# A change to a kernel

A Trainium2 kernel in raw Bass. Each change is traced through the code before it is run; then its result is given, and at the end why.

## The inputs

The reference program's inputs, by name, type and shape:

~~~text
x: float32 [32, 256, 128]
adj: float32 [32, 256, 256]
L0_gnn_w_se: float32 [3, 128]
L0_gnn_b_se: float32 [3]
L0_gnn_conv1_w: float32 [128, 128, 1]
L0_gnn_bn1_g: float32 [128]
L0_gnn_bn1_b: float32 [128]
L0_gnn_bn1_m: float32 [128]
L0_gnn_bn1_v: float32 [128]
L0_gnn_conv2_w: float32 [128, 128, 17]
L0_gnn_bn2_g: float32 [128]
L0_gnn_bn2_b: float32 [128]
L0_gnn_bn2_m: float32 [128]
L0_gnn_bn2_v: float32 [128]
L0_gnn_w_msg: float32 [128, 128]
L0_gnn_b_msg: float32 [128]
L0_gnn_w_ih: float32 [384, 256]
L0_gnn_b_ih: float32 [384]
L0_gnn_w_hh: float32 [384, 128]
L0_gnn_b_hh: float32 [384]
L0_ffn_gate_w: float32 [128, 16]
L0_ffn_gate_b: float32 [16]
L0_ffn_w1: float32 [16, 128, 256]
L0_ffn_w2: float32 [16, 128, 256]
L0_ffn_w3: float32 [16, 256, 128]
L1_gnn_W_t: float32 [128, 128]
L1_gnn_b_t: float32 [128]
L1_gnn_W_h: float32 [128, 128]
L1_gnn_theta: float32 [128, 128]
L1_ffn_gate_w: float32 [128, 8]
L1_ffn_gate_b: float32 [8]
L1_ffn_w1: float32 [8, 128, 512]
L1_ffn_b1: float32 [8, 512]
L1_ffn_w2: float32 [8, 512, 128]
L1_ffn_b2: float32 [8, 128]
L2_gnn_W_rel: float32 [128, 128]
L2_gnn_b_rel: float32 [128]
L2_gnn_W_root: float32 [128, 128]
L2_gnn_ln_gamma: float32 [128]
L2_gnn_ln_beta: float32 [128]
L2_ffn_W_fx: float32 [512, 128]
L2_ffn_b_fx: float32 [512]
L2_ffn_W_x: float32 [512, 128]
L2_ffn_b_x: float32 [512]
L2_ffn_W_slice: float32 [64, 64]
L2_ffn_b_slice: float32 [64]
L2_ffn_temperature: float32 [1, 8, 1, 1]
L2_ffn_hy_in_w: float32 [1168, 512]
L2_ffn_hy_conv_w: float32 [640, 3]
L2_ffn_hy_conv_b: float32 [640]
L2_ffn_hy_dt_bias: float32 [8]
L2_ffn_hy_A_log: float32 [8]
L2_ffn_hy_D: float32 [8]
L2_ffn_hy_fcD_w: float32 [8, 512]
L2_ffn_hy_norm_w: float32 [512]
L2_ffn_hy_out_w: float32 [512, 512]
L2_ffn_out_w: float32 [128, 512]
L2_ffn_out_b: float32 [128]
L3_gnn_Wq: float32 [128, 128]
L3_gnn_Wk: float32 [128, 128]
L3_gnn_Wv: float32 [128, 128]
L3_gnn_Wo: float32 [128, 128]
L3_gnn_bo: float32 [128]
L3_ffn_ln1_w: float32 [128]
L3_ffn_ln2_w: float32 [128]
L3_ffn_wq: float32 [128, 128]
L3_ffn_wk: float32 [64, 128]
L3_ffn_wv: float32 [64, 128]
L3_ffn_wo: float32 [128, 128]
L3_ffn_router_w: float32 [8, 128]
L3_ffn_w1: float32 [8, 341, 128]
L3_ffn_w2: float32 [8, 128, 341]
L3_ffn_w3: float32 [8, 341, 128]
~~~

## The kernel

This version passes the check below. Parts that the changes do not touch are left out, as marked.

~~~python
from contextlib import ExitStack
import numpy as np
import concourse.bass as bass
from concourse import mybir
F32 = mybir.dt.float32
I32 = mybir.dt.int32
U32 = mybir.dt.uint32
ALU = mybir.AluOpType
ACT = mybir.ActivationFunctionType
AX = mybir.AxisListType
ds = bass.ds
P = 128
D = 128
GRAPHS, NODES = 32, 256
TILES = GRAPHS * NODES // P
TURN = 512
TT = TURN // P
TURNS = GRAPHS * NODES // TURN
EPS = 1e-5
RMS_EPS = 1e-6
def every_turn(eng, body, count=TURNS):
# ... lines 22 to 32 left out
class Layout:
    def __init__(self, **fields):
        self.at, self.cols = {}, 0
        for name, (rows, cols) in fields.items():
            self.at[name] = (self.cols, rows, cols)
            self.cols += cols
    def view(self, region, name):
        c, rows, cols = self.at[name]
        return region[0:rows, c:c + cols]
    def pack(self, arrays):
        out = np.zeros((P, self.cols), np.float32)
        for name, (c, rows, cols) in self.at.items():
            out[0:rows, c:c + cols] = np.reshape(arrays[name], (rows, cols))
# ... lines 46 to 80 left out
        ins = v.tensor_scalar(h[:, k, :], c.src[:, t, :], c.rstd[:, ds(t, 1)], c.shift[:, ds(t, 1)],
                              ALU.mult, ALU.add)
# ... lines 83 to 85 left out
        ins = v.bn_stats(c.bn[:, k, :], c.xs[:, k, :])
# ... lines 87 to 92 left out
        ins = v.bn_aggr(c.mv[:, k, :], c.bn[:, k, :])
# ... lines 94 to 100 left out
def wait_past(eng, sem, value):
    if not isinstance(value, int) or value > 0:
        eng.wait_ge(sem, value)
def tiles4(ap):
    return ap.rearrange("p (k d) -> p k d", k=TT)
def phase_gnn0(nc, c):
# ... lines 107 to 112 left out
    with ExitStack() as ctx:
# ... lines 114 to 118 left out
        hT = [sb(f"hT{i}", [P, TURN]) for i in range(2)]
# ... lines 120 to 132 left out
        B = c.bank
        consts = sem("consts"); consts_pow = sem("consts_pow"); vlink0 = sem("vlink0")
        h_ready = sem("h_ready")
        hT_ps, hT_ready = sem("hT_ps"), sem("hT_ready")
# ... lines 137 to 149 left out
        with nc.Block() as block:
            @block.sync
            def _(sp):
                def load(t, par, first, last):
                    if not first and not (isinstance(t, int) and t == 1):
# ... lines 155 to 162 left out
            def _(v):
# ... lines 164 to 183 left out
                def turn(t, par, first, last):
# ... lines 185 to 208 left out
                    v.scalar_tensor_tensor(q[:], B[1][:], scale2, hT[par][:], ALU.mult, ALU.add).then_inc(xpre_ready, 1)
# ... lines 210 to 215 left out
                    v.scalar_tensor_tensor(outT[:], B[7][:], -1.0, hT[par][:], ALU.mult, ALU.add).then_inc(h_minus_n, 1)
# ... lines 217 to 222 left out
                residual(TURNS - 1)
            @block.scalar
            def _(a):
                def evac_hT(t, par):
                    a.wait_ge(hT_ps, t + 1)
                    a.activation(hT[par][:], B[0][:], ACT.Copy).then_inc(hT_ready, 1)
# ... lines 229 to 261 left out
            def _(pe):
                mm = pe.matmul
                def to_features(t):
                    pe.wait_ge(h_ready, t + 1)
                    for k in range(TT):
                        ins = pe.transpose(B[0][:, k * P:(k + 1) * P], h[:, k, :], c.ident[:])
                    ins.then_inc(hT_ps, 1)
                def to_tokens(t):
                    pe.wait_ge(outT_ready, t + 1)
                    for k in range(TT):
                        ins = pe.transpose(B[0][:, k * P:(k + 1) * P], outT[:, k * P:(k + 1) * P], c.ident[:])
                    ins.then_inc(out_ps, 1)
                to_features(0)
                def turn(t, par, first, last):
                    hTp = hT[par]
                    pe.wait_ge(hT_ready, t + 1)
# ... lines 278 to 330 left out
                to_tokens(TURNS - 1)
# ... lines 332 to 371 left out
def moe_router(nc, c, name, m, w, r):
    E, B = m.count, c.bank
    with ExitStack() as ctx:
# ... lines 375 to 379 left out
        hT = [sb(f"hT{i}", [P, TURN]) for i in range(2)]
        h_ready, hT_ps, hT_ready, logits_ps, logits_ready = (sem(n) for n in "h_ready hT_ps hT_ready logits_ps logits_ready".split())
        stored = [sem(f"stored{i}") for i in range(2)]
        with nc.Block() as block:
            @block.sync
            def _(sp):
# ... lines 386 to 389 left out
                for par in range(2):
                    sp.wait_ge(stored[par], 16 * TURNS // 2)
# ... lines 392 to 411 left out
            def _(a):
                def turn(t, par, first, last):
                    a.wait_ge(hT_ps, t + 1)
                    wait_past(a, logits_ps, t - 1)
                    if "ln2" in w:
                        a.activation(hT[par][:], B[par][:], ACT.Copy, scale=w["ln2"]).then_inc(hT_ready, 1)
                    else:
                        a.activation(hT[par][:], B[par][:], ACT.Copy).then_inc(hT_ready, 1)
                every_turn(a, turn)
            @block.tensor
            def _(pe):
                def to_features(t, par):
                    pe.wait_ge(h_ready, t + 1)
                    wait_past(pe, hT_ready, t - 1)
                    for k in range(TT):
                        ins = pe.transpose(B[par][:, k * P:(k + 1) * P], h[par][:, k, :], c.ident[:])
                    ins.then_inc(hT_ps, 1)
                to_features(0, 0)
                def turn(t, par, first, last):
                    if not last:
                        to_features(t + 1, 1 - par)
                    pe.wait_ge(hT_ready, t + 1)
                    wait_past(pe, logits_ready, t - 1)
                    for k in range(TT):
                        ins = pe.matmul(B[2 + par][:, k * E:(k + 1) * E], hT[par][:, k * P:(k + 1) * P], w["gate_w"],
# ... lines 437 to 440 left out
    E, B = m.count, c.bank
# ... lines 442 to 565 left out
def moe_inverse(nc, c, name, m, w, r):
    B = c.bank
    STEPS = TT * m.top
    with ExitStack() as ctx:
# ... lines 570 to 578 left out
        with nc.Block() as block:
            @block.vector
            def _(v):
# ... lines 582 to 592 left out
                v.wait_ge(used_ps, TURNS)
# ... lines 594 to 609 left out
def moe_experts(nc, c, name, m, w, r):
    E, NCH, B = m.count, m.chunks, c.bank
# ... lines 612 to 617 left out
    with ExitStack() as ctx:
# ... lines 619 to 645 left out
        def near_end(q):
            return isinstance(q, int) and q >= QUADS - 2
        with nc.Block() as block:
# ... lines 649 to 755 left out
            def _(pe):
                def to_features(q, par):
                    pe.wait_ge(gathered[par], 8 * Q * (q - par) + 16 * Q)
                    wait_past(pe, xT_ready, q)
                    for k in range(Q):
                        ins = pe.transpose(B[0][:, k * P:(k + 1) * P], rows_in[par][:, k, :], c.ident[:])
# ... lines 762 to 777 left out
                def transpose_hidden(q, par, k):
# ... lines 779 to 781 left out
                    for ch in range(NCH):
                        ins = pe.transpose(B[5][:, ch * P:(ch + 1) * P], hid[k][:, ch * P:(ch + 1) * P], c.ident[:])
# ... lines 784 to 810 left out
def moe_combine(nc, c, name, m, w, r):
    with ExitStack() as ctx:
# ... lines 813 to 822 left out
        with nc.Block() as block:
            @block.sync
            def _(sp):
                def load(t, par, first, last):
                    wait_past(sp, used, t - 1)
                    for k in range(m.top):
                        sp.dma_start(y[par][k][:], c.y_turns[k * TURNS + t]).then_inc(loaded[par], 16)
# ... lines 830 to 863 left out
def phase_gnn1(nc, c):
# ... lines 865 to 867 left out
    B = c.bank
    with ExitStack() as ctx:
# ... lines 870 to 874 left out
        hT = [sb(f"hT{i}", [P, TURN]) for i in range(2)]
# ... lines 876 to 885 left out
        h_ready, hT_ps, hT_ready = sem("h_ready"), sem("hT_ps"), sem("hT_ready")
# ... lines 887 to 891 left out
        elu_ready, x_sum, stats = sem("elu_ready"), sem("x_sum"), sem("stats")
        with nc.Block() as block:
# ... lines 894 to 910 left out
            def _(v):
# ... lines 912 to 926 left out
                def turn(t, par, first, last):
# ... lines 928 to 945 left out
                    then(v, v.tensor_tensor(c.xs[:], tiles4(B[7][:]), c.X[:, ds(t * TT, TT), :], ALU.add), x_sum, t + 1)
# ... lines 947 to 949 left out
            def _(a):
                def front(t, par):
                    a.wait_ge(hT_ps, t + 1)
                    a.activation(hT[par][:], B[0][:], ACT.Copy).then_inc(hT_ready, 1)
# ... lines 954 to 966 left out
            def _(pe):
                mm = pe.matmul
                def to_features(t):
                    pe.wait_ge(h_ready, t + 1)
                    wait_past(pe, hT_ready, t)
                    for k in range(TT):
                        ins = pe.transpose(B[0][:, k * P:(k + 1) * P], h[:, k, :], c.ident[:])
                    ins.then_inc(hT_ps, 1)
                def front(t, par):
# ... lines 976 to 984 left out
                    pe.wait_ge(hT_ready, t + 1)
                    for bank, weight, done, used in ((B[1], "theta", f_ps, f_ready), (B[2], "w_t", gate_ps, gpre_ready),
                                                     (B[3], "w_h", het_ps, het_ready)):
                        wait_past(pe, used, t)
                        for k in range(TT):
                            ins = mm(bank[:, k * P:(k + 1) * P], hT[par][:, k * P:(k + 1) * P], w[weight], start=True, stop=True)
# ... lines 991 to 1006 left out
def phase_gnn2(nc, c):
# ... lines 1008 to 1010 left out
    B = c.bank
    def wide(ap):
        return ap[:, None, :].broadcast_to([P, TT, D])
    with ExitStack() as ctx:
# ... lines 1015 to 1021 left out
        hT = [sb(f"hT{i}", [P, TURN]) for i in range(2)]
# ... lines 1023 to 1029 left out
        hT_ps, hT_ready, agg_ps, agg_ready = sem("hT_ps"), sem("hT_ready"), sem("agg_ps"), sem("agg_ready")
        conv_ps, tail, x_sum, stats = sem("conv_ps"), sem("tail"), sem("x_sum"), sem("stats")
        with nc.Block() as block:
# ... lines 1033 to 1053 left out
            def _(v):
# ... lines 1055 to 1072 left out
                def turn(t, par, first, last):
# ... lines 1074 to 1079 left out
                    then(v, v.tensor_tensor(c.xs[:], conv, c.X[:, ds(t * TT, TT), :], ALU.add), x_sum, t + 1)
# ... lines 1081 to 1083 left out
            def _(a):
                def turn(t, par, first, last):
                    a.wait_ge(hT_ps, t + 1)
                    a.activation(hT[par][:], B[0][:], ACT.Copy).then_inc(hT_ready, 1)
# ... lines 1088 to 1091 left out
            def _(pe):
                mm = pe.matmul
                def turn(t, par, first, last):
                    pe.wait_ge(h_ready, t + 1)
                    wait_past(pe, hT_ready, t)
                    for k in range(TT):
                        ins = pe.transpose(B[0][:, k * P:(k + 1) * P], h[par][:, k, :], c.ident[:])
# ... lines 1099 to 1106 left out
                    wait_past(pe, x_sum, t - 1)
                    pe.wait_ge(hT_ready, t + 1)
                    pe.wait_ge(agg_ready, t + 1)
                    for k in range(TT):
                        mm(B[2 + par][:, k * P:(k + 1) * P], aggT[:, k * P:(k + 1) * P], w["w_rel"], start=True, stop=False)
                        ins = mm(B[2 + par][:, k * P:(k + 1) * P], hT[par][:, k * P:(k + 1) * P], w["w_root"], start=False, stop=True)
# ... lines 1113 to 1116 left out
KC = IN2 // P
# ... lines 1118 to 1124 left out
def phase_ffn2(nc, c):
# ... lines 1126 to 1135 left out
    B = c.bank
# ... lines 1137 to 1141 left out
    with ExitStack() as ctx:
# ... lines 1143 to 1146 left out
        h, hT, xmT = sb("h", [P, TT, D]), sb("hT", [P, TURN]), sb("xmT", [P, KC, TURN])
# ... lines 1148 to 1171 left out
        (setup, a_exp, h_ready, hT_ps, hT_ready, fx_ps, fx_ready, xm_ps, xm_ready, lg_ps, soft, weights, lg_ready, lg_exp,
# ... lines 1173 to 1176 left out
         otT_ready, pm_ps, pm_ready, swT_ps, swT_ready, fin_ps, x_sum, x_done, stats) = (sem(n) for n in (
             "setup a_exp h_ready hT_ps hT_ready fx_ps fx_ready xm_ps xm_ready lg_ps soft weights lg_ready lg_exp "
# ... lines 1179 to 1182 left out
             "otT_ready pm_ps pm_ready swT_ps swT_ready fin_ps x_sum x_done stats").split())
        with nc.Block() as block:
# ... lines 1185 to 1200 left out
            def _(v):
# ... lines 1202 to 1245 left out
                def residual(t):
                    v.wait_ge(fin_ps, t + 1)
                    then(v, v.tensor_tensor(c.xs[:], tiles4(B[4][:]), c.X[:, ds(t * TT, TT), :], ALU.add), x_sum, t + 1)
# ... lines 1249 to 1269 left out
                def turn(t, par, first, last):
# ... lines 1271 to 1346 left out
                    if not (isinstance(t, int) and t >= TURNS - 2):
# ... lines 1348 to 1352 left out
                residual(TURNS - 1)
            @block.scalar
            def _(a):
                a.activation(neg_a[:], w["a_log"], ACT.Exp).then_inc(a_exp, 1)
                def evac_hT(t):
                    a.wait_ge(hT_ps, t + 1)
                    a.activation(hT[:], B[0][:], ACT.Copy).then_inc(hT_ready, 1)
# ... lines 1360 to 1439 left out
                tail_y(TURNS - 1)
                tail_o(TURNS - 1)
                tail_p(TURNS - 1)
            @block.tensor
            def _(pe):
                mm = pe.matmul
                def to_features(t):
                    pe.wait_ge(h_ready, t + 1)
                    wait_past(pe, swT_ready, t * TT - TT)
                    for k in range(TT):
                        ins = pe.transpose(B[0][:, k * P:(k + 1) * P], h[:, k, :], c.ident[:])
                    ins.then_inc(hT_ps, 1)
                def fx_piece(t, k):
                    pe.wait_ge(hT_ready, t + 1)
                    wait_past(pe, fx_ready, t * TT + k)
                    mm(B[1][:], hT[:, k * P:(k + 1) * P], w["w_fx"], start=True, stop=True).then_inc(fx_ps, 1)
                def xm_piece(t, j):
                    wait_past(pe, xm_ready, t * KC + j)
                    mm(B[2][:], w["w_x"][:, j * P:(j + 1) * P], hT[:], start=True, stop=True).then_inc(xm_ps, 1)
# ... lines 1459 to 1464 left out
                def swT_piece(t, par, k, hT_turn):
                    if k == 0:
                        pe.wait_ge(hT_ready, hT_turn)
                    wait_past(pe, swT_ready, t * TT + k)
                    for j in range(KC):
                        ins = pe.transpose(B[0][:, j * P:(j + 1) * P], sw[par][:, k, j * P:(j + 1) * P], c.ident[:])
                    ins.then_inc(swT_ps, 1)
                def tail_y(t, now):
# ... lines 1473 to 1475 left out
                    for k in range(KC):
                        ins = pe.transpose(B[4][:, k * P:(k + 1) * P], yn[:, k * P:(k + 1) * P], c.ident[:])
# ... lines 1478 to 1509 left out
                def turn(t, par, first, last):
                    more = not last
                    pe.wait_ge(fx_ready, t * TT + TT)
                    wait_past(pe, x_sum, t - 1)
# ... lines 1514 to 1551 left out
                    if more:
                        fx_piece(t + 1, 1)
                        xm_piece(t + 1, 1)
                    if not first:
                        tail_p(t - 1, t)
                        tail_fin(t - 1)
                    pe.wait_ge(xT_ready, t + 1)
                    for k in range(KC):
                        ins = pe.transpose(B[5][:, k * P:(k + 1) * P], xT[:, k, :], c.ident[:])
                    ins.then_inc(xt_ps, 1)
                    pe.wait_ge(bct_ready, t + 1)
                    for d in range(2):
                        ins = mm(B[7][:, d * P:(d + 1) * P], Bt[:], Cpad[:, 2 * d:2 * d + P], start=True, stop=True)
                    for k in range(KC):
                        ins = mm(B[7][:, 2 * P:2 * P + HEADS2], xT[:, k, :], fcd[:, k, :], start=(k == 0), stop=(k == KC - 1))
                    ins.then_inc(G_ps, 1)
                    if more:
                        for k in range(2, 4):
                            fx_piece(t + 1, k)
                            xm_piece(t + 1, k)
                        lg_piece(t + 1, 0)
                        lg_piece(t + 1, 1)
                    def decays(q):
                        d = q // 2
                        pe.wait_ge(a_run_ready, t * 2 + d + 1)
                        if q == 0:
                            pe.wait_ge(gm_ready, t + 1)
                            pe.wait_ge(g8_ready, t + 1)
                        if q >= 2:
                            pe.wait_ge(decay_ready, t * 4 + q - 1)
                        mm(B[6 + q % 2][:], masks[:, 1 - d, :], a_run[d][:, (q % 2) * 4:(q % 2) * 4 + 4, :].rearrange("p a n -> p (a n)"),
                           start=True, stop=True).then_inc(D_ps, 1)
                    decays(0)
                    decays(1)
                    swT_piece(t, par, 0, t + 2 if more else t + 1)
                    swT_piece(t, par, 1, None)
                    decays(2)
                    decays(3)
                    if more:
                        lg_piece(t + 1, 2)
                    swT_piece(t, par, 2, None)
                    pe.wait_ge(decay_ready, t * 4 + 4)
                    pe.wait_ge(xdt_ready, t * 2 + 2)
                    for hd in range(HEADS2):
                        for d in range(2):
                            ins = mm(B[5][:, hd * HD2:(hd + 1) * HD2], decay[2 * d + hd // 4][:, hd % 4, :],
                                     xdt[d][:, hd * HD2:(hd + 1) * HD2], start=(d == 0), stop=(d == 1))
                    ins.then_inc(y_ps, 1)
                    if more:
                        lg_piece(t + 1, 3)
                    swT_piece(t, par, 3, None)
                every_turn(pe, turn)
                tail_y(TURNS - 1, None)
                tail_o(TURNS - 1, None)
                tail_p(TURNS - 1, None)
                tail_fin(TURNS - 1)
HD_G, HD_A = 16, 32
LAYOUT["gnn3"] = Layout(wq=(P, D), wk=(P, D), wv=(P, D), qmask=(P, 8), wo=(P, D), bo=(P, D))
LAYOUT["att3"] = Layout(ln1=(P, 1), wq=(P, D), wq_rot=(P, D), wk=(P, D), wk_rot=(P, D), wv=(P, D), cos=(P, NODES),
                        sin=(P, NODES), qmask=(P, 4), far=(P, 384), wo=(P, D))
def phase_attention(nc, c, name):
    L = LAYOUT[name]
    W = c.block[name]
    w = {n: L.view(W, n) for n in L.at}
    B = c.bank
    causal = name == "att3"
    NH = 4 if causal else 8
    U = 2 * NH
    SPAN = [(0, 128), (128, 256)] if causal else [(0, 256), (256, 256)]
    BLOCKS = [(0, 0, 0), (1, 0, 128), (1, 1, 256)] if causal else [(0, 0, 0), (1, 0, 128), (0, 1, 256), (1, 1, 384)]
    WIDTH = 384 if causal else 512
    SCORE_BANKS = [B[2], B[3], B[5]]
    bank_of = [u % 3 for u in range(U)]
    if U == 16:
        bank_of[15] = 1
    back = []
    for u in range(U):
        k = 1
        while bank_of[(u - k) % U] != bank_of[u]:
            k += 1
# ... lines 1632 to 1638 stand in the diff
        def sb(n, shape, dt=F32):
            return ctx.enter_context(nc.sbuf_tensor(f"{name}_{n}", shape, dt))
        def sem(n):
            return c.sem(f"{name}_{n}")
        h = sb("h", [P, TT, D])
        hT = sb("hT", [P, TURN])
        qm = [sb(f"qm{i}", [P, NH, TURN]) for i in range(2)]
        kT = [sb(f"kT{i}", [P, TURN]) for i in range(2)]
        VW = 32
        vv = [sb(f"v{i}", [P, TT, NH, VW]) for i in range(2)]
        low = [sb(f"low{u}", [P, 2]) for u in range(4)]
        prob = [sb(f"prob{u}", [P, 512]) for u in range(4)]
        probT = [sb(f"probT{u}", [P, 512]) for u in range(2)]
        sums, rsum = [sb(f"sums{i}", [P, TT, NH]) for i in range(2)], sb("rsum", [P, TT, NH])
        OB = 1 if causal else 2
        oe = [sb(f"oe{i}", [P, TURN]) for i in range(OB)]
        on, onT = sb("on", [P, TT, D]), sb("onT", [P, TURN])
        if causal:
            t1, qk = sb("t1", [P, TURN]), sb("qk", [P, TURN])
            bn2, mv2, ve2, rs2 = sb("bn2", [P, TT, 6]), sb("mv2", [P, TT, 2]), sb("ve2", [P, TT]), sb("rs2", [P, TT])
        else:
            nla = [sb(f"nla{i}", [P, 4, NODES]) for i in range(2)]
            tiny, minus1 = sb("tiny", [P, 1]), sb("minus1", [P, 1])
        (fill, h_ready, hT_ps, hT_ready, q_ps, q_ready, k_ps, k_ready, v_ps, v_ready, sc_ps, low_ready, exp_ready, pt_ps,
         pt_ready, pv_ps, oe0_ready, oT_ps, rsum_ready, on_ready, onT_ps, onT_ready, fin_ps, x_sum, x_done, stats) = (sem(n) for n in (
             "fill h_ready hT_ps hT_ready q_ps q_ready k_ps k_ready v_ps v_ready sc_ps low_ready exp_ready pt_ps "
             "pt_ready pv_ps oe0_ready oT_ps rsum_ready on_ready onT_ps onT_ready fin_ps x_sum x_done stats").split())
        if causal:
            (rms, rms2, ve2_ready, rs2_ready, rope) = (sem(n) for n in "rms rms2 ve2_ready rs2_ready rope".split())
# ... lines 1668 to 1674 stand in the diff
            elif not first:
                do(t - 1, u - lag + U)
        with nc.Block() as block:
            @block.sync
            def _(sp):
                if not causal:
                    def load(t, par, first, last):
                        if not first:
                            wait_past(sp, low_ready, (t - 1) * U)
                        sp.dma_start(nla[par][:], c.adj[t]).then_inc(adj_ready[par], 16)
                    every_turn(sp, load)
            @block.gpsimd
            def _(g):
                def front(t, par):
                    if causal:
                        g.wait_ge(ve2_ready, t + 1)
                        g.tensor_tensor(rs2[:], ve2[:], c.minus_half[:, 0:TT], ALU.pow).then_inc(rs2_ready, 1)
                    else:
                        g.wait_ge(log_ready, t + 1)
                        g.tensor_tensor(nla[par][:], nla[par][:], minus1[:, 0:1, None].broadcast_to([P, 4, NODES]),
                                        ALU.mult).then_inc(nla_ready, 1)
                if not causal:
                    g.memset(minus1[:], -1.0).then_inc(minus1_ready, 1)
                    g.wait_ge(minus1_ready, 1)
                front(0, 0)
                def turn(t, par, first, last):
                    if not last:
                        front(t + 1, 1 - par)
                every_turn(g, turn)
            @block.vector
            def _(v):
                if not causal:
                    v.memset(tiny[:], 1e-6)
                    v.memset(vv[0][:, :, :, HD_G:], 0.0)
                    v.memset(vv[1][:, :, :, HD_G:], 0.0).then_inc(fill, 1)
                def front_n(t, par):
                    if not causal:
                        wait_past(v, hT_ps, t)
                        normalise(v, c, t, h).then_inc(h_ready, 1)
                        return
                    for k in range(TT):
                        at = ds(t * TT + k, 1)
                        ins = v.tensor_scalar(c.X1[:, at, :], c.X[:, at, :], c.rstd[:, at], c.shift[:, at], ALU.mult, ALU.add)
                    then(v, ins, rms, t * 3 + 1)
                    hold(v, c)
                    for k in range(TT):
                        ins = v.bn_stats(bn2[:, k, :], c.X1[:, ds(t * TT + k, 1), :])
                    then(v, ins, rms, t * 3 + 2)
                    hold(v, c)
                    for k in range(TT):
                        ins = v.bn_aggr(mv2[:, k, :], bn2[:, k, :])
                    then(v, ins, rms, t * 3 + 3)
                    mean_square(v, ve2, mv2, rms2, t, ve2_ready)
                def front_h(t, par):
                    v.wait_ge(rs2_ready, t + 1)
                    wait_past(v, hT_ps, t)
                    for k in range(TT):
                        ins = v.tensor_scalar(h[:, k, :], c.X1[:, ds(t * TT + k, 1), :], rs2[:, k:k + 1], None, ALU.mult)
                    ins.then_inc(h_ready, 1)
                def rope_into(t, n, ps, done, out):
                    v.wait_ge(ps, t + 1)
                    def two(ap):
                        return ap.rearrange("p (g n) -> p g n", g=2)
                    wide = [w[x][:, None, :].broadcast_to([P, 2, NODES]) for x in ("cos", "sin")]
                    v.tensor_tensor(two(t1[:]), two(B[1][:]), wide[0], ALU.mult)
                    then(v, v.tensor_tensor(two(B[0][:]), two(B[0][:]), wide[1], ALU.mult), rope, n + 1)
                    return v.tensor_tensor(out[:], B[0][:], t1[:], ALU.add)
                def rope_q(t, par):
                    then(v, rope_into(t, t * 3, q_ps, None, qk), rope, t * 3 + 2)
                    for i in range(NH):
                        ins = v.tensor_scalar(qm[par][:, i, :], qk[:], w["qmask"][:, i:i + 1], None, ALU.mult)
                    ins.then_inc(q_ready, 1)
                def rope_k(t, par):
                    rope_into(t, t * 3 + 2, k_ps, None, kT[par]).then_inc(k_ready, 1)
                def scores_low(t, par, u):
                    n, g = t * U + u, u // NH
                    v.wait_ge(sc_ps, n + 1)
                    hold(v, c, 2 + u % 4)
                    bank = SCORE_BANKS[bank_of[u]]
                    for qt, (c0, keys) in enumerate(SPAN):
                        blk = bank[:, c0:c0 + keys]
                        other = w["far"][:, c0:c0 + keys] if causal else nla[par][:, 2 * g + qt, :]
                        ins = v.tensor_tensor_reduce(blk, blk, other, 1.0, FLT_MAX, ALU.add, ALU.min, low[u % 4][:, qt:qt + 1])
                    ins.then_inc(low_ready, 1)
                def evac_T(t, u):
                    n = t * U + u
                    v.wait_ge(pt_ps, n + 1)
                    wait_past(v, pv_ps, n - 1)
                    v.tensor_copy(probT[u % 2][:, 0:WIDTH], B[4][:, 0:WIDTH]).then_inc(pt_ready, 1)
                def norm_o(t, par):
                    v.wait_ge(oT_ps, t + 1)
                    then(v, v.reciprocal(rsum[:], sums[par][:]), rsum_ready, t + 1)
                    hd, heads = (HD_A, 4) if causal else (HD_G, 4)
# ... lines 1768 to 1774 stand in the diff
                    v.wait_ge(fin_ps, t + 1)
                    rows_ = ds(t * TT, TT)
                    if causal:
                        then(v, v.tensor_tensor(c.xs[:], tiles4(FIN[:]), c.X1[:, rows_, :], ALU.add), x_sum, t + 1)
                        v.tensor_tensor(c.X[:, rows_, :], c.X[:, rows_, :], c.xs[:], ALU.add)
                        v.tensor_scalar(c.X1[:, rows_, :], c.xs[:], 1.0, None, ALU.mult)
                        finish_rows(v, c, stats, t, store=False)
                    else:
                        then(v, v.tensor_tensor(c.xs[:], tiles4(FIN[:]), c.X[:, rows_, :], ALU.add), x_sum, t + 1)
                        then(v, v.tensor_tensor(c.xs[:], c.xs[:], w["bo"][:, None, :].broadcast_to([P, TT, D]), ALU.add), x_done, t + 1)
                        finish_rows(v, c, stats, t)
                front_n(0, 0)
                if causal:
                    front_h(0, 0)
                    rope_q(0, 0)
                    rope_k(0, 0)
                def tail(t, par, u):
                    if u == AT["evac"] and not causal:
                        v.wait_ge(pv_ps, (t + 1) * U)
                        v.tensor_copy(oe[1][:], B[7][:]).then_inc(oe1_ready, 1)
                    if u == AT["norm_o"]:
                        norm_o(t, par)
                    if u == AT["rows"]:
                        new_rows(t, par)
                def turn(t, par, first, last):
                    for u in range(U):
                        if not causal and u == 0:
                            v.wait_ge(nla_ready, t + 1)
                        scores_low(t, par, u)
                        lagged(t, u, LAG_T, first, evac_T)
                        if not first:
                            tail(t - 1, 1 - par, u)
                        if not last:
                            if u == AT["front_n"]:
                                front_n(t + 1, 1 - par)
                            if causal and u == AT["front_h"]:
                                front_h(t + 1, 1 - par)
                            if causal and u == AT["rope_q"]:
                                rope_q(t + 1, 1 - par)
                            if causal and u == AT["rope_k"]:
                                rope_k(t + 1, 1 - par)
                every_turn(v, turn)
                for u in range(U - LAG_T, U):
                    evac_T(TURNS - 1, u)
                for u in range(U):
                    tail(TURNS - 1, 1, u)
            @block.scalar
            def _(a):
                def log_adj(t, par):
                    a.wait_ge(adj_ready[par], 8 * (t - par) + 16)
                    a.activation(nla[par][:], nla[par][:], ACT.Ln, bias=tiny[:]).then_inc(log_ready, 1)
                def evac_hT(t, par):
                    a.wait_ge(hT_ps, t + 1)
                    if causal:
                        a.activation(hT[:], HT[:], ACT.Copy, scale=w["ln1"]).then_inc(hT_ready, 1)
                    else:
                        a.activation(hT[:], HT[:], ACT.Copy).then_inc(hT_ready, 1)
                def evac_q(t, par, i):
                    a.wait_ge(q_ps, t + 1)
                    a.activation(qm[par][:, i, :], B[1][:], ACT.Copy, scale=w["qmask"][:, i:i + 1]).then_inc(q_ready, 1)
                def evac_k(t, par):
                    a.wait_ge(k_ps, t + 1)
                    a.activation(kT[par][:], B[0][:], ACT.Copy).then_inc(k_ready, 1)
                def evac_v(t, par):
                    a.wait_ge(v_ps, t + 1)
                    width = VW if causal else HD_G
                    a.activation(vv[par][:, :, :, 0:width], B[1][:].rearrange("p (k i d) -> p k i d", k=TT, i=NH), ACT.Copy).then_inc(v_ready, 1)
                def exp(t, par, u):
                    n = t * U + u
                    a.wait_ge(low_ready, n + 1)
                    wait_past(a, pt_ps, n - 3)
                    bank = SCORE_BANKS[bank_of[u]]
                    for qt, (c0, keys) in enumerate(SPAN):
                        ins = a.activation(prob[u % 4][:, c0:c0 + keys], bank[:, c0:c0 + keys], ACT.Exp,
                                           bias=low[u % 4][:, qt:qt + 1], scale=-1.0,
                                           accum_out=sums[par][:, 2 * (u // NH) + qt, u % NH:u % NH + 1])
                    ins.then_inc(exp_ready, 1)
                def tail(t, u):
                    if u == AT["evac"]:
                        a.wait_ge(pv_ps, (t + 1) * U)
                        a.activation(oe[0][:], B[6][:], ACT.Copy).then_inc(oe0_ready, 1)
                    if u == AT["onT"]:
                        a.wait_ge(onT_ps, t + 1)
                        a.activation(onT[:], ONT[:], ACT.Copy).then_inc(onT_ready, 1)
                if not causal:
                    a.wait_ge(fill, 1)
                    log_adj(0, 0)
                evac_hT(0, 0)
                if not causal:
                    for i in range(NH):
                        evac_q(0, 0, i)
                    evac_k(0, 0)
                evac_v(0, 0)
                def turn(t, par, first, last):
                    for u in range(U):
                        exp(t, par, u)
                        if not first:
                            tail(t - 1, u)
                        if not last:
                            if not causal:
                                if u == AT["front_n"]:
                                    log_adj(t + 1, 1 - par)
                                if AT["k"] <= u < AT["k"] + NH // 2:
                                    evac_q(t + 1, 1 - par, 2 * (u - AT["k"]))
                                    evac_q(t + 1, 1 - par, 2 * (u - AT["k"]) + 1)
                                if u == AT["k"] + NH // 2 - 1:
                                    evac_k(t + 1, 1 - par)
                            if u == AT["hT"]:
                                evac_hT(t + 1, 1 - par)
                            if u == AT["v"]:
                                evac_v(t + 1, 1 - par)
                every_turn(a, turn)
                for u in range(U):
                    tail(TURNS - 1, u)
            @block.tensor
            def _(pe):
                mm = pe.matmul
# ... lines 1892 to 1905 stand in the diff
                    ins.then_inc(q_ps, 1)
                def k_proj(t):
                    if causal:
                        pe.wait_ge(q_ready, t + 1)
                        mm(B[1][:], w["wk"], hT[:], start=True, stop=True)
                        ins = mm(B[0][:], w["wk_rot"], hT[:], start=True, stop=True)
                    else:
                        ins = mm(B[0][:], w["wk"], hT[:], start=True, stop=True)
                    ins.then_inc(k_ps, 1)
                def v_proj(t):
                    if causal:
                        pe.wait_ge(k_ready, t + 1)
                    else:
                        pe.wait_ge(q_ready, t * NH + NH)
                    for k in range(TT):
                        ins = mm(B[1][:, k * P:(k + 1) * P], hT[:, k * P:(k + 1) * P], w["wv"], start=True, stop=True)
                    ins.then_inc(v_ps, 1)
                def scores(t, par, u):
                    n, g, i = t * U + u, u // NH, u % NH
                    if u == 0:
                        pe.wait_ge(q_ready, (t + 1) * QN)
                        pe.wait_ge(k_ready, t + 1)
                    wait_past(pe, exp_ready, n - back[u] + 1)
                    for qt, (c0, keys) in enumerate(SPAN):
                        q0 = g * NODES + qt * P
                        ins = mm(SCORE_BANKS[bank_of[u]][:, c0:c0 + keys], qm[par][:, i, q0:q0 + P],
                                 kT[par][:, g * NODES:g * NODES + keys], start=True, stop=True)
                    ins.then_inc(sc_ps, 1)
                def turn_T(t, u):
                    n = t * U + u
                    pe.wait_ge(exp_ready, n + 1)
                    wait_past(pe, pt_ready, n)
                    for qt, kt, col in BLOCKS:
                        src = SPAN[qt][0] + kt * P
                        ins = pe.transpose(B[4][:, col:col + P], prob[u % 4][:, src:src + P], c.ident[:])
                    ins.then_inc(pt_ps, 1)
                def product_v(par_of):
                    def do(t, u):
                        n, g, i = t * U + u, u // NH, u % NH
                        par = par_of(t, u)
                        pe.wait_ge(pt_ready, n + 1)
                        if u == 0:
                            pe.wait_ge(v_ready, t + 1)
                            wait_past(pe, oe0_ready, t)
                            if not causal:
                                wait_past(pe, oe1_ready, t)
                        q = 32 * (i % 4)
                        pT = probT[u % 2]
                        bank = B[6 + i // 4]
                        for kt in range(2):
                            if causal and kt == 1:
                                dst, src = bank[q:q + 32, g * NODES + P:(g + 1) * NODES], pT[:, 256:384]
                            else:
                                dst, src = bank[q:q + 32, g * NODES:(g + 1) * NODES], pT[:, kt * 256:kt * 256 + 256]
                            ins = mm(dst, vv[par][:, 2 * g + kt, i, :], src, start=(kt == 0), stop=(kt == 1), skip_group_check=True)
                        ins.then_inc(pv_ps, 1)
                    return do
# ... lines 1963 to 1982 stand in the diff
                    if u == AT["final"]:
                        pe.wait_ge(onT_ready, t + 1)
                        for k in range(TT):
                            ins = mm(FIN[:, k * P:(k + 1) * P], onT[:, k * P:(k + 1) * P], w["wo"], start=True, stop=True)
                        ins.then_inc(fin_ps, 1)
                if not causal:
                    pe.wait_ge(fill, 1)
                to_features(0)
                q_proj(0)
                k_proj(0)
                v_proj(0)
                def turn(t, par, first, last):
                    pv = product_v(lambda tt, uu: par if tt is t else 1 - par)
                    for u in range(U):
                        scores(t, par, u)
                        lagged(t, u, LAG_T, first, turn_T)
                        lagged(t, u, LAG_PV, first, pv)
                        if not first:
                            tail(t - 1, u)
                        if not last:
                            if u == AT["t"]:
                                to_features(t + 1)
                            if u == AT["q"]:
                                q_proj(t + 1)
                            if u == AT["k"]:
                                k_proj(t + 1)
                            if u == AT["v"]:
                                v_proj(t + 1)
                every_turn(pe, turn)
                last_pv = product_v(lambda tt, uu: 1)
                for u in range(U, U + LAG_PV):
                    if u - LAG_T < U:
                        turn_T(TURNS - 1, u - LAG_T)
                    last_pv(TURNS - 1, u - LAG_PV)
                for u in range(U):
                    tail(TURNS - 1, u)
PHASES = {"gnn0": phase_gnn0, "gnn1": phase_gnn1, "gnn2": phase_gnn2,
          "ffn2": phase_ffn2,
          "gnn3": lambda nc, c: phase_attention(nc, c, "gnn3"), "att3": lambda nc, c: phase_attention(nc, c, "att3")}
PHASES.update({n: (lambda nc, c, n=n: phase_moe(nc, c, n)) for n in MOE})
def program(nc, dram, order):
    with ExitStack() as ctx:
        c = Core()
        c.order, c.dram = order, dram
        c.adjT, c.adj = (dram[n].rearrange("(t k p) n -> t p k n", p=P, k=4) for n in ("adjT", "adj"))
        def sb(name, shape, dt=F32):
            return ctx.enter_context(nc.sbuf_tensor(name, shape, dt))
        c.sem = lambda name: ctx.enter_context(nc.semaphore(name))
        c.X = sb("X", [P, TILES, D])
        c.MV, c.bn, c.mv = sb("MV", [P, TILES, 2]), sb("bn", [P, TT, 6]), sb("mv", [P, TT, 2])
        c.xs = sb("xs", [P, TT, D])
        c.tick = sb("tick", [P, 6])
        c.var_eps, c.rstd, c.shift, c.minus_half = (sb(n, [P, TILES]) for n in ("var_eps", "rstd", "shift", "minus_half"))
        c.ident = sb("ident", [P, P])
        cols = [LAYOUT[n].cols for n in order] + [0]
        size = max(cols[k] + cols[k + 1] + SPARE.get(order[k], 0) for k in range(len(order)))
        arena = sb("constants", [P, size])
        c.block = {n: arena[:, 0:cols[k]] if k % 2 == 0 else arena[:, size - cols[k]:size] for k, n in enumerate(order)}
        c.spare = {}
        for k, n in enumerate(order):
            if n in SPARE:
                low = cols[k] if k % 2 == 0 else cols[k + 1]
                c.spare[n] = arena[:, low:low + SPARE[n]]
        c.bank = [ctx.enter_context(nc.psum_tensor(f"bank{i}", [P, 512], F32)) for i in range(8)]
        c.dma_sem = {(name, n, i): c.sem(f"{name}_{n}{i}") for name in MOE for n in ("gathered", "scattered") for i in range(2)}
        c.w_ready = {n: c.sem("w_ready_" + n) for n in order}
        x_in, zeroed, ident_ready, xs_ready, stats, x_out = (
            c.sem(n) for n in ("x_in", "zeroed", "ident_ready", "xs_ready", "stats", "x_out"))
        x_tiles = dram["x"].rearrange("(t p) d -> p t d", p=P)
        out_tiles = dram["out"].rearrange("(t p) d -> p t d", p=P)
        c.h_rows = nc.dram_tensor("h_rows", (TOKENS, D), F32, kind="Internal").ap()
        slots = max(m.tiles for m in MOE.values()) * P
        c.y_rows = nc.dram_tensor("y_rows", (2 * TOKENS + slots, D), F32, kind="Internal").ap()
        c.h_turns = c.h_rows.rearrange("(t k p) d -> t p k d", p=P, k=TT)
        c.y_turns = c.y_rows[0:2 * TOKENS].rearrange("(t k p) d -> t p k d", p=P, k=TT)
        with nc.Block() as block:
            @block.sync
            def _(sp):
                for k in range(4):
                    sp.dma_start(c.X[:, 16 * k:16 * k + 16, :], x_tiles[:, 16 * k:16 * k + 16, :]).then_inc(x_in, 16)
                    sp.wait_ge(x_in, 16 * k + 16)
            @block.gpsimd
            def _(g):
                g.memset(c.minus_half[:], -0.5)
                g.memset(c.tick[:], 0.0)
                g.memset(c.ident[:], 0.0).then_inc(zeroed, 1)
                g.wait_ge(zeroed, 1)
                g.affine_select(out=c.ident[:], in_=c.ident[:], compare_op=ALU.not_equal, fill=1.0, base=0,
# ... lines 2071 to 2102 left out
def rows(a):
    return np.broadcast_to(np.reshape(a, (1, -1)), (P, np.size(a)))
def moe_numbers(m):
    lane = np.arange(P)[:, None]
    return dict(order=rows(m.count - np.arange(m.count)), tile_no=rows(np.arange(m.tiles)), lane_no=rows(np.arange(P)),
                token1=lane + P * np.arange(TILES) + 1, spare1=2 * TOKENS + lane + P * np.arange(m.tiles) + 1)
def layout_arrays(inp):
# ... lines 2110 to 2114 left out
    out["gnn0"] = dict(
        conv1=a["conv1_w"][:, :, 0].T, conv2=a["conv2_w"].transpose(1, 2, 0), w_se=a["w_se"].T, b_se=a["b_se"],
        bn=np.stack([a[f"bn{l}_{k}"] for l in (1, 2) for k in "gbmv"], 1), w_msg=a["w_msg"].T, b_msg=rows(a["b_msg"]),
        w_ih=a["w_ih"].reshape(3, D, 2, D).transpose(3, 2, 0, 1), w_hh=a["w_hh"].reshape(3, D, D).transpose(2, 0, 1),
        b_ih=a["b_ih"].reshape(3, D).T, b_hh=a["b_hh"].reshape(3, D).T)
    for name, prefix in (("ffn0", "L0_ffn_"), ("ffn1", "L1_ffn_")):
# ... lines 2121 to 2123 left out
        out[name] = dict(gate_w=a["gate_w"], gate_b=rows(a["gate_b"]), w1=first.transpose(1, 0, 2),
                         w3=second.reshape(m.count, m.chunks, P, D).transpose(2, 0, 1, 3), **moe_numbers(m))
    out["ffn1"].update(b1=rows(a["b1"]), b2=rows(a["b2"]))
    a = of("L1_gnn_")
    out["gnn1"] = dict(theta=a["theta"], w_t=a["W_t"], w_h=a["W_h"], b_t=rows(a["b_t"]))
    a = of("L2_gnn_")
    out["gnn2"] = dict(w_rel=a["W_rel"], w_root=a["W_root"], b_rel=rows(a["b_rel"]), gamma=rows(a["ln_gamma"]), beta=rows(a["ln_beta"]))
# ... lines 2131 to 2139 left out
    out["ffn2"] = dict(
        w_fx=a["W_fx"].T, b_fx=rows(a["b_fx"]), w_x=a["W_x"].T, b_x=a["b_x"].reshape(KC, P).T, w_slice=diagonal,
        b_slice=rows(np.tile(a["b_slice"], HEADS2)), temp=rows(a["temperature"]), in_w=chunks(a["hy_in_w"].T),
        conv_x=chunks(conv[:IN2]), convb_x=cb[:IN2].reshape(KC, P).T,
        conv_bc=conv[IN2:].reshape(2, NS2, TAPS2).transpose(1, 0, 2), convb_bc=cb[IN2:].reshape(2, NS2).T,
        dt_bias=rows(np.tile(a["hy_dt_bias"], 2)), a_log=rows(np.tile(a["hy_A_log"], 2)), skip=rows(a["hy_D"]),
        fcd=chunks(a["hy_fcD_w"].T), norm_w=rows(a["hy_norm_w"]), hy_out=chunks(a["hy_out_w"].T),
        out_w=chunks(a["out_w"].T), out_b=rows(a["out_b"]),
# ... lines 2148 to 2151 left out
    out["gnn3"] = dict(wq=a["Wq"].T, wk=a["Wk"].T, wv=a["Wv"].T, qmask=head * np.float32(-HD_G ** -0.5), wo=a["Wo"].T,
                       bo=rows(a["bo"]))
# ... lines 2154 to 2161 left out
    out["att3"] = dict(
# ... lines 2163 to 2169 left out
    out["ffn3"] = dict(ln2=a["ln2_w"], gate_w=a["router_w"].T, w1=first.transpose(2, 0, 1),
# ... lines 2171 to 2187 left out
~~~

## The check

Each version is built for the chip and then run in the instruction-level simulator with its race detector on. The run must end, and the outputs must be finite and agree with the reference within bounds. A version can fail by a data race, a semaphore race, a deadlock, NaN or inf, wrong values, a read of memory that it has not written, or a refusal by the build. The simulator fills memory that was never written with NaN and refuses most reads of bytes that still belong to an earlier tile.

## Change 1, to the kernel above

~~~diff
--- before.py
+++ after.py
@@ -1632,7 +1632,7 @@
         back.append(k)
     LAG_T, LAG_PV = 2, 3
     if causal:
-        AT = dict(evac=2, oT=3, norm_o=3, onT=4, final=5, rows=5, front_n=4, front_h=5, t=5, hT=5, q=6, rope_q=6, k=7, rope_k=7, v=7, vevac=7)
+        AT = dict(evac=2, oT=3, norm_o=3, onT=4, final=5, rows=6, front_n=0, front_h=1, t=2, hT=2, q=3, rope_q=4, k=5, rope_k=6, v=7)
     else:
         AT = dict(evac=2, oT=4, norm_o=5, onT=6, final=8, rows=9, front_n=8, t=9, hT=9, q=10, k=11, v=15)
     with ExitStack() as ctx:
@@ -1668,7 +1668,7 @@
         else:
             adj_ready = [sem(f"adj_ready{i}") for i in range(2)]
             (minus1_ready, log_ready, nla_ready, oe1_ready) = (sem(n) for n in "minus1_ready log_ready nla_ready oe1_ready".split())
-        HT, ONT, FIN = (B[1], B[1], B[0]) if causal else (B[0], B[0], B[1])
+        HT, OT, ONT, FIN = (B[7], (B[7],), B[7], B[7]) if causal else (B[0], (B[0], B[1]), B[0], B[1])
         def lagged(t, u, lag, first, do):
             if u >= lag:
                 do(t, u - lag)
@@ -1768,7 +1768,7 @@
                     for j in range(OB):
                         some = slice(j * heads, (j + 1) * heads)
                         ins = v.tensor_tensor(on[:].rearrange("p k (i d) -> p k i d", d=hd)[:, :, some, :],
-                                              B[j][:].rearrange("p (k i d) -> p k i d", k=TT, d=32)[:, :, :, 0:hd],
+                                              OT[j][:].rearrange("p (k i d) -> p k i d", k=TT, d=32)[:, :, :, 0:hd],
                                               rsum[:, :, some, None].broadcast_to([P, TT, heads, hd]), ALU.mult)
                     ins.then_inc(on_ready, 1)
                 def new_rows(t, par):
@@ -1892,14 +1892,15 @@
                 QN = 1 if causal else NH
                 def to_features(t):
                     pe.wait_ge(h_ready, t + 1)
-                    wait_past(pe, onT_ready, t - 1)
+                    wait_past(pe, x_sum if causal else onT_ready, t - 1)
                     for k in range(TT):
                         ins = pe.transpose(HT[:, k * P:(k + 1) * P], h[:, k, :], c.ident[:])
                     ins.then_inc(hT_ps, 1)
                 def q_proj(t):
                     pe.wait_ge(hT_ready, t + 1)
                     wait_past(pe, v_ready, t)
-                    wait_past(pe, x_sum, t - 1)
+                    if not causal:
+                        wait_past(pe, x_sum, t - 1)
                     ins = mm(B[1][:], w["wq"], hT[:], start=True, stop=True)
                     if causal:
                         ins = mm(B[0][:], w["wq_rot"], hT[:], start=True, stop=True)
@@ -1963,20 +1964,20 @@
                 def tail(t, u):
                     if u == AT["oT"]:
                         pe.wait_ge(oe0_ready, t + 1)
-                        if not causal:
+                        if causal:
+                            if not (isinstance(t, int) and t >= TURNS - 2):
+                                pe.wait_ge(hT_ready, t + 3)
+                        else:
                             pe.wait_ge(oe1_ready, t + 1)
                             if not (isinstance(t, int) and t == TURNS - 1):
                                 pe.wait_ge(v_ready, t + 2)
-                        if not (isinstance(t, int) and t == TURNS - 1):
-                            pe.wait_ge(k_ready, t + 2)
+                                pe.wait_ge(k_ready, t + 2)
                         for j in range(OB):
                             for k in range(TT):
-                                ins = pe.transpose(B[j][:, k * P:(k + 1) * P], oe[j][:, k * P:(k + 1) * P], c.ident[:])
+                                ins = pe.transpose(OT[j][:, k * P:(k + 1) * P], oe[j][:, k * P:(k + 1) * P], c.ident[:])
                         ins.then_inc(oT_ps, 1)
                     if u == AT["onT"]:
                         pe.wait_ge(on_ready, t + 1)
-                        if causal and not (isinstance(t, int) and t == TURNS - 1):
-                            pe.wait_ge(v_ready, t + 2)
                         for k in range(TT):
                             ins = pe.transpose(ONT[:, k * P:(k + 1) * P], on[:, k, :], c.ident[:])
                         ins.then_inc(onT_ps, 1)
~~~

### Trace

**Step 1. The diff, hunk by hunk.**
- Hunk 1, causal `AT` (att3 only): `rows` 5→6, `front_n` 4→0, `front_h` 5→1, `t` and `hT` 5→2, `q` 6→3, `rope_q` 6→4, `k` 7→5, `rope_k` 7→6. `v` stays 7 and `vevac` is dropped.
- Hunk 2: causal `HT`, `ONT`, `FIN` and the new tuple `OT` all become bank 7. The other branch names its old banks.
- Hunk 3: `norm_o` reads `OT[j]` in place of `B[j]`.
- Hunk 4: `to_features` waits on `x_sum` in place of `onT_ready` when causal, with the same value `t - 1`. Causal `q_proj` loses its `x_sum` wait.
- Hunk 5: the PE `tail` at `oT` waits, when causal, on `hT_ready >= t + 3`. The `k_ready` wait becomes non-causal only. The transposes write `OT[j]`. At `onT` the causal `v_ready` wait goes.

**Step 2. Names and sizes.** Does any line still use `AT["vevac"]`? The printed uses in `phase_attention` are `evac`, `norm_o`, `rows`, `front_n`, `front_h`, `rope_q`, `rope_k`, `k`, `hT`, `v`, `t`, `q`, `oT`, `onT` and `final`, all of them present. `OB = 1 if causal else 2` matches the lengths of `OT`. No buffer is added.

**Step 3. Is bank 7 free in att3?** `product_v` takes `bank = B[6 + i // 4]` with `i = u % NH` and `NH = 4`, so only bank 6 is written. The `B[7]` read in the vector `tail` stands under `not causal`. Scores use banks 2, 3 and 5, `turn_T` bank 4, and the projections banks 0 and 1. Bank 7 therefore belongs to the four new users alone, in the order that the PE issues them. A transpose into it is a TensorE write to PSUM, and `evac_hT`, `norm_o` and `new_rows` read it from ScalarE or VectorE, so the operands are legal.

**Step 4. Trip 0 of the PE, projections for turn 1.** Before the loop come `to_features(0)`, `q_proj(0)`, `k_proj(0)` and `v_proj(0)`. Turn 0 then runs `to_features(1)` at u=2: `h_ready >= 2`, and `wait_past(pe, x_sum, 0)`, which is skipped since `value > 0` is false.

Is bank 7 still being read by `evac_hT(0)` at that point? `q_proj(0)` already waited `hT_ready >= 1`, so that read has ended.

`q_proj(1)` at u=3 waits `hT_ready >= 2` and `v_ready >= 1`. The latter frees bank 1, and `v_proj(0)` waited `k_ready >= 1`, which covers bank 0 read by `rope_k(0)`. The lost `x_sum` wait protected bank 0 when `FIN` lived there; with `FIN` in bank 7 nothing else in the tail touches bank 0.

**Step 5. Can the moved vector work starve the PE in trip 0?** On VectorE, `front_n(1)` is at u=0 and `front_h(1)` at u=1, where it waits for `rs2_ready >= 2` from GpSimd's `front(1, 1)`. That waits only for `ve2_ready`. The PE at u=2 gets `h_ready = 2`.

ScalarE runs `evac_hT(1)` at u=2, and the PE runs `q_proj(1)` at u=3. `rope_q(1)` at vector u=4 gives `q_ready = 2`, which `k_proj(1)` needs at u=5. `rope_k(1)` at u=6 gives `k_ready = 2`, which `v_proj(1)` needs at u=7. Each producer stands at an earlier u than its consumer, so trip 0 runs through.

Could `front_h(1)` overwrite `h` under a transpose? `wait_past(v, hT_ps, t)` with t=1 waits for `hT_ps >= 1`, carried by the last transpose of `to_features(0)`. The Trainium skill's tensor engine page says matmuls start and complete in program order, so all four are done.

**Step 6. Trip 1 of the PE, up to u=2.** At u=0, 1 and 2 the lagged calls finish turn 0: `turn_T(0, 6)` and `turn_T(0, 7)` at u=0 and 1, then products 5, 6 and 7 at u=0, 1 and 2. `tail(0, u)` has nothing on the PE before u=3. Then `if u == AT["t"]` with u=2 calls `to_features(2)`, whose waits are:
- `pe.wait_ge(h_ready, 3)`: VectorE gives this at u=1 of turn 1 with `front_h(2)`.
- `wait_past(pe, x_sum, 1)`: a real wait, since 1 > 0.

Who brings `x_sum` to 1? The only printed causal increment is in `new_rows(t, par)`: `then(v, v.tensor_tensor(c.xs[:], tiles4(FIN[:]), ...), x_sum, t + 1)`. The body of `then` is left out, but its last argument shows the count reached after turn t, so `new_rows(0)` is what makes it 1.

**Step 7. Where does `new_rows(0)` run, and what does it need?** The vector `turn` calls `tail(t - 1, 1 - par, u)`, so `tail(0, ...)` runs in turn 1, and `if u == AT["rows"]` places `new_rows(0)` at u=6. Its first line, `v.wait_ge(fin_ps, t + 1)`, waits for `fin_ps >= 1`. The PE gives that in `tail(0, 5)`, `if u == AT["final"]`, which is in turn 1 at u=5, with `ins.then_inc(fin_ps, 1)`.

The PE stream of turn 1 therefore has the wait for `x_sum >= 1` at u=2, and the matmuls that lead to `x_sum = 1` at u=5, later in the same stream. The waiting instruction stands before its own cause.

**Step 8. Is there an escape?** Could the PE pass the wait? The wait stands on the PE's own stream, and the reordering that the Trainium skill grants TensorE is only a weight load pulled ahead of matmuls, not matmuls passing an earlier wait.

Could VectorE reach u=6 regardless? At u=3 `scores_low(1, 1, 3)` waits `sc_ps >= 12`, while the PE has issued scores only through n = 10, so `sc_ps` stops at 11. ScalarE at u=2 enters `evac_hT(2)` and waits for `hT_ps >= 3`, which `to_features(2)` was to give. All three engines stop in turn 1.

Is the value an off-by-one only in appearance? The old slots had `t=5` after `onT=4`, so `onT_ready >= t - 1` asked for an evacuation already issued in the same trip. The old `q_proj` wait on `x_sum` at u=6 also came after `final=5` and `rows=5`. The new place is ahead of both `final` and `rows`. At u=2 of turn t the latest finished output is `new_rows(t - 2)`, giving `x_sum = t - 1`, while `to_features(t + 1)` asks for t. A middle trip, turn 7, would ask for 7 with at most 6 available, so the gap is not peculiar to the first turns. The body of `every_turn` is left out, but no peeling changes the order inside a turn.

**Step 9. The remaining places.** `hT_ready >= t + 3` at `oT` in turn 1 with t=0 asks for `evac_hT(2)`, which ScalarE has at u=2 before u=3. That matches the new slots and excludes t = 14 and 15 for the drain. Inside the tail, `oT`, `norm_o`, `onT`, the `onT` evacuation and `final` chain through `oT_ps`, `on_ready`, `onT_ps` and `onT_ready`, so one bank serves them in turn. The removed `v_ready` and `k_ready` waits guarded banks 0 and 1, which the causal tail no longer uses. For gnn3 the banks and waits are unchanged: `x_sum` in `q_proj` stays, and `v_ready` then `k_ready` stay under the same condition.

**Step 10. Weighing.** The sharing of bank 7 is otherwise ordered, and no race was found in att3 before turn 1, u=2. The wait in `to_features(2)` for `x_sum >= 1` depends on PE work queued behind it, on every schedule. The forecast is that att3 stops in its second turn with PE, VectorE and ScalarE waiting on each other.

Verdict before the run: it deadlocks (chance of passing: 3 in 100).

### Result

The version deadlocked.

~~~text
DeadlockException: Deadlock detected!
simulate(): machine quiescent with 28 timeline(s) still parked — deadlock:
  core 0 I-17644: parked on SemWait { wait: SyncWait { sync_type: semaphore, id: 217, ant_name: Some("att3_ve2_ready"), wait_mode: sem_ge_reg, wait_value: None, wait_reg: Some("Pool_tmp_17641") }, receive_overhead_ns: 35 }
  core 0 I-17832: parked on SemWait { wait: SyncWait { sync_type: semaphore, id: 137, ant_name: Some("att3_sc_ps"), wait_mode: sem_ge_imm, wait_value: Some(12), wait_reg: None }, receive_overhead_ns: 7 }
  core 0 I-18666: parked on SemWait { wait: SyncWait { sync_type: semaphore, id: 238, ant_name: Some("att3_hT_ps"), wait_mode: sem_ge_imm, wait_value: Some(3), wait_reg: None }, receive_overhead_ns: 8 }
  core 0 I-19052: parked on SemWait { wait: SyncWait { sync_type: semaphore, id: 212, ant_name: Some("att3_x_sum"), wait_mode: sem_ge_imm, wait_value: Some(1), wait_reg: None }, receive_overhead_ns: 29 }
[cut]
~~~

## Trying a fix

Steps 6 to 8 found it: `att3_x_sum` 1 is PE in `to_features(2)`, `att3_hT_ps` 3 ScalarE, `att3_sc_ps` 12 VectorE. The moved `t` slot precedes `rows`. Bank 7's previous result there is turn t - 2's, so the causal value must be `t - 2`.

~~~diff
--- before.py
+++ after.py
@@ -1893,5 +1893,5 @@
                 def to_features(t):
                     pe.wait_ge(h_ready, t + 1)
-                    wait_past(pe, x_sum if causal else onT_ready, t - 1)
+                    wait_past(pe, x_sum if causal else onT_ready, t - 2 if causal else t - 1)
                     for k in range(TT):
                         ins = pe.transpose(HT[:, k * P:(k + 1) * P], h[:, k, :], c.ident[:])
~~~

At u=2 of turn t, `to_features(t + 1)` now asks for `x_sum >= t - 1`, given by `new_rows(t - 2)` in the previous turn. That was the last bank 7 read before these transposes. The risk is the end, where `oT` for turns 14 and 15 has no direct `x_sum` wait; the `low_ready`, `exp_ready` and `pt_ready` chains pass through VectorE after the earlier `new_rows`, so order likely holds. Sizes stay unchanged. Chance of passing: 89 in 100.

The patched version passed the check.

The pass confirms that `t - 2` ends the deadlock and that bank 7 stayed free of races in the simulator; the patched version was not run on a chip. The patch cures the fault: it asks for the read that frees bank 7 and no later one. It gives up no slot and no bank move, and leaves gnn3 at `t - 1`. The text before the patch uses `t` in two senses: in turn t bank 7's previous result is that of turn t - 2, while for the argument `t` of `to_features` it is that of turn t - 3, and the count `x_sum` then holds is `t - 2`. The printed code shows no other place to mend. The order before the last `oT` transposes was not tested alone.

## Why change 1 failed

The deciding rule comes from the code: the PE's wait for `x_sum` stood ahead of the PE's own `final` matmuls, which `new_rows(0)`, the only source of that count, needs through `fin_ps`. The Trainium skill's tensor engine page lets only LDWEIGHTS be pulled ahead, and its hang page names unsatisfiable waits as a cause, so a chip would hang too (not run). Before the change, `onT_ready` guarded `HT` in bank 1, and the `x_sum` wait in `q_proj`, placed after `final`, guarded `FIN` in bank 0.

The trace in hindsight. The forecast was right, and by the true cause. Steps 6 and 7 decided it, and the waits that step 8 worked out for VectorE and ScalarE recur in the message (the 11 is counted from the code). The patched version bears out the gap of one.

Step 9 is slightly false: it "excludes t = 14 and 15 for the drain". The tail for 14 runs inside turn 15, where there is no `evac_hT(16)`; only 15 is drained after the loop. Step 5 also says too much with "Each producer stands at an earlier u than its consumer": `to_features(1)` and `evac_hT(1)` share u=2, and `v_proj(1)` and `evac_v(1)` share u=7. Trip 0 still runs through, because in neither pair does the PE's part wait for the ScalarE part that follows it.

Step 8 used the left-out body of `every_turn` only to say that peeling keeps the order inside a turn. Step 6 read the count from the left-out `then`; the parked `x_sum` agrees. The pass supports the bank 7 ordering, in the simulator only.

To carry over. When pipeline slots move and a wait is retargeted to a later event, work out for one middle turn the highest count that can exist at the new slot, and check that neither the event's producer nor any work that it needs, directly or through other engines, stands behind the wait in the same engine's stream.
